# A change to a kernel

A Trainium2 kernel in raw Bass. Each change is traced through the code before it is run; then its result is given, and at the end why.

## The inputs

From the reference program:

~~~python
kernel_name = 'mk_gps_d1_gnn_r16_032e58'
~~~

The reference program's inputs, by name, type and shape:

~~~text
x: float32 [3125, 256]
src: int32 [103125]
dst: int32 [103125]
edge_type_8: int32 [103125]
L0_gnn_weights: float32 [3, 8, 256, 256]
L0_gnn_roots: float32 [3, 256, 256]
L0_gnn_biases: float32 [3, 256]
L0_mix_W_qkv: float32 [256, 384]
L0_mix_W_out: float32 [128, 256]
L0_mix_b_out: float32 [256]
L0_ffn_Wr: float32 [256, 8]
L0_ffn_br: float32 [8]
L0_ffn_ln_g: float32 [8, 256]
L0_ffn_ln_b: float32 [8, 256]
L0_ffn_W1: float32 [8, 256, 1024]
L0_ffn_b1: float32 [8, 1024]
L0_ffn_W2: float32 [8, 1024, 256]
L0_ffn_b2: float32 [8, 256]
~~~

## The kernel

This version passes the check below. Parts that the changes do not touch are left out, as marked.

~~~python
import concourse.bass as bass
from concourse import mybir
from collections import namedtuple
from contextlib import ExitStack
F32 = mybir.dt.float32
I32 = mybir.dt.int32
U32 = mybir.dt.uint32
ALU = mybir.AluOpType
ACT = mybir.ActivationFunctionType
AXX = mybir.AxisListType.X
P = 128
N_NODES, D = 3125, 256
KD = D // P
NT = -(-N_NODES // P)
NP = NT * P
LAST = N_NODES - (NT - 1) * P
TG = 5
# ... lines 18 to 22 left out
CH = 11
# ... lines 24 to 45 left out
PREP = dict(bias=1, turn=2, stage=4, qkv=6, qkv_out=9)
# ... lines 47 to 58 left out
EXP, HF = 8, 1024
HC = HF // P
TOPK = 2
SLOT_T = (TOPK * N_NODES + EXP * (P - 1)) // P
SLOT_T += SLOT_T % 2
SLOTS = SLOT_T * P
XS_T = SLOT_T + 3
# ... lines 66 to 72 stand in the diff
    ctx = ExitStack()
    with ctx:
        ctx.enter_context(nc.allow_non_contiguous_dma(reason="short bias and window columns"))
        def sb(name, shape, dt=F32):
            return ctx.enter_context(nc.sbuf_tensor(name, shape, dt))
# ... lines 78 to 84 stand in the diff
        ident = sb("ident", [P, P])
        ones = sb("ones", [P, P])
        zcol = sb("zcol", [P, 1])
        iota_w = sb("iota_w", [P, IOTA])
        stats = sb("stats", [P, NT, 6])
# ... lines 90 to 96 left out
        pad_pos = sb("pad_pos", [P, TOPK, NT])
        pos = sb("pos", [P, TOPK, NT], I32)
        flag = sb("flag", [P, 1], I32)
        arena = sb("arena", [P, ARENA])
        used = [0]
        def carve(n):
            a = arena[:, used[0]:used[0] + n]
            used[0] += n
            assert used[0] <= ARENA, used[0]
            return a
# ... lines 107 to 127 left out
        mark = used[0]
# ... lines 129 to 143 left out
        used[0] = mark
# ... lines 145 to 151 left out
        q_tile = wqkv_w[:, 3 * P:4 * P]
        mctx = wqkv_w[:, 4 * P:4 * P + D]
        wout_sb = carve(D)
        bout_sb = carve(D)
        nkmax = carve(1)
# ... lines 157 to 168 stand in the diff
        pr = carve(NT * EXP).rearrange("p (t e) -> p t e", t=NT)
        hit = [carve(NT * EXP).rearrange("p (t e) -> p t e", t=NT) for _ in range(TOPK)]
        chosen = carve(NT * EXP).rearrange("p (t e) -> p t e", t=NT)
        top = carve(NT * 8).rearrange("p (t e) -> p t e", t=NT)
        topi = carve(NT * 8).bitcast(U32).rearrange("p (t e) -> p t e", t=NT)
# ... lines 174 to 181 left out
        slot_exp = carve(XS_T).bitcast(I32)
        slot_expf = carve(XS_T)
        spos = carve(NT)
        ytok = carve(TG * D).rearrange("p (c n) -> p c n", c=TG)
        yT = carve(TG * KD * P).rearrange("p (c k n) -> p c k n", c=TG, k=KD)
        used[0] -= TG * KD * P
        before = carve(NT * EXP).rearrange("p (t e) -> p t e", t=NT)
        tile_cnt = carve(EXP * NT).rearrange("p (e t) -> p e t", t=NT)
        upto = carve(EXP * NT).rearrange("p (e t) -> p e t", t=NT)
# ... lines 191 to 204 stand in the diff
        NODE_BANK, TURN_BANK, ROUTER_BANK = 3, 4, 5
        PREP_BANKS, CTX_BANK, IOTA_BANK = (5, 6), 3, 7
        GEN_BANKS = ((0, 1), (2, 6))
        names = """edge_in gb_in wrel_in mixw_in ffw_in win_out win_in out_st
            const pads agg_clean src_made edges_made edge_turned edge_back viol_sum flag_set
            var_made sd_made xn_made
            ix_ready hot_ready tile_mm tile_add folded node_ready stage_full agg_zero node_mm hn_made
            rows_st hn_turned hT_made
            x_biased xrow_made x_turned x_staged h_staged qkv_mm qkv_out
# ... lines 214 to 229 stand in the diff
        def wait(eng, s, v):
            if isinstance(v, int) and v <= 0:
                return
            eng.wait_ge(S[s] if isinstance(s, str) else s, v)
        def wait_apart(eng, s, v):
            wait(eng, s, v)
            eng.nop(nofuse=True)
        def steps(eng, n, body):
            body(0)
            with eng.Fori(1, n) as i:
                body(i)
        def spans(eng, body):
            body(Span(0, -1, 0))
            with eng.Fori(0, PAIRS) as i:
# ... lines 244 to 247 left out
        def is_int(v, n):
            return isinstance(v, int) and v == n
# ... lines 250 to 273 left out
        def _(sp):
            sp.wait_ge(S["pads"], 1)
            for g in range(NG):
                full = min(TG * (g + 1), NT - 1)
                sp.dma_start(xtok[:, TG * g:full, :], x[TG * g * P:full * P, :].rearrange("(t p) d -> p t d", p=P)).then_inc(s_x[g], 16)
# ... lines 279 to 283 left out
            for g in range(NG):
                sp.wait_ge(S["xn_made"], g + 1)
                sp.dma_start(rows_dram[0].rearrange("(t p) c -> p t c", p=P)[:, TG * g:TG * (g + 1), :], hT_all[:, TG * g:TG * (g + 1), :]).then_inc(s_first[g], 16)
# ... lines 287 to 291 left out
            sp.dma_start(bout_sb, bout.rearrange("(o n) -> o n", o=1).to_broadcast([P, D])).then_inc(S["mixw_in"], 16)
            xs_tiles = xs_dram.rearrange("(t p) d -> p t d", p=P)
            sp.wait_ge(S["const"], 9)
            def zeros(n):
                return zrow[:, :].unsqueeze(1).to_broadcast([P, n, D])
            for l in range(LAYERS - 1):
                def store(t):
                    sp.wait_ge(S["hn_made"], NT * l + t + 1)
                    sp.dma_start(rows_of(l + 1, t), hn).then_inc(S["rows_st"], 16)
                    if l == 0:
                        sp.dma_start(xs_tiles[:, bass.ds(t * ZERO_T, ZERO_T), :], zeros(ZERO_T)).then_inc(S["zero_st"], 16)
                steps(sp, NT, store)
                if l == 0:
                    sp.dma_start(xs_tiles[:, NT * ZERO_T:XS_T, :], zeros(XS_T - NT * ZERO_T)).then_inc(S["zero_st"], 16)
                    sp.dma_start(ys_dram[SLOTS:XS_T * P, :].rearrange("(t p) d -> p t d", p=P), zeros(XS_T - SLOT_T)).then_inc(S["zero_st"], 16)
                sp.wait_ge(S["node_mm"], NT * (l + 1))
                layer_weights(l + 1)
# ... lines 309 to 359 stand in the diff
                    sp.dma_start(out[g * TG * P:(g + 1) * TG * P, :].rearrange("(t p) d -> p t d", p=P), xtok[:, g * TG:(g + 1) * TG, :]).then_inc(S["out_st"], 16)
                else:
                    sp.dma_start(out[g * TG * P:(NT - 1) * P, :].rearrange("(t p) d -> p t d", p=P), xtok[:, g * TG:NT - 1, :]).then_inc(S["out_st"], 16)
                    sp.dma_start(out[(NT - 1) * P:N_NODES, :], xtok[0:LAST, NT - 1, :]).then_inc(S["out_st"], 16)
            sp.wait_ge(S["out_st"], 16 * (NG + 1))
        @block.gpsimd
        def _(pool):
# ... lines 367 to 371 left out
            nc.gpsimd.memset(ident[:, :], 0.0).then_inc(S["const"], 1)
# ... lines 373 to 388 left out
            for l in range(LAYERS):
                if l > 0:
                    pool.wait_ge(S["rows_st"], 16 * NT * l)
                def gather(slot):
                    nc.gpsimd.indirect_dma_start(
                        out=gath[:, slot, :], out_offset=None, in_=rows_dram[l],
                        in_offset=bass.IndirectOffsetOnAxis(ap=idx_ring[:, slot:slot + 1], axis=0)).then_inc(s_gath[slot], 16)
# ... lines 396 to 418 left out
            pool.wait_ge(S["zero_st"], 16 * (NT + 2))
            pool.wait_ge(S["slots_made"], 1)
            for t in range(NT):
                for c in range(TOPK):
                    nc.gpsimd.indirect_dma_start(out=xs_dram, out_offset=bass.IndirectOffsetOnAxis(ap=pos[:, c, t:t + 1], axis=0),
                                                 in_=hT_all[:, t, :], in_offset=None).then_inc(S["scat_st"], 16)
            for c in range(2):
                pool.wait_ge(s_ys[c], 16 * (SLOT_T // 2))
            for g in range(NG):
                for c in range(TOPK):
                    b = (2 * g + c) % 4
                    if g >= 2:
                        pool.wait_ge(S["combined"], TOPK * TG * (g - 1))
                    for j in range(TG):
                        nc.gpsimd.indirect_dma_start(out=back[b][:, j, :], out_offset=None, in_=ys_dram,
                                                     in_offset=bass.IndirectOffsetOnAxis(ap=pos[:, c, g * TG + j:g * TG + j + 1], axis=0)).then_inc(s_back[b], 16)
        @block.scalar
        def _(act):
# ... lines 437 to 442 left out
            def edge_back(b, o, n0, n1):
                act.wait_ge(S["edge_turned"], b + 1)
                nc.scalar.copy(o[:, n0 * P:n1 * P], bank[b][:, 0:(n1 - n0) * P]).then_inc(S["edge_back"], 1)
# ... lines 446 to 457 left out
            def ring(l, s, a, half, n):
                q = CPS * s.m + a
                wait(act, "tile_mm", ETILES * l + (CH * (q - 1) if not isinstance(q, int) or q >= 2 else 0))
                nc.scalar.copy(idx_ring[:, CH * half:CH * half + n], idx_i[:, bass.ds(CH * q, n)]).then_inc(S["ix_ready"], 1)
            def h_stage(l, t):
# ... lines 463 to 467 left out
                nc.scalar.copy(hT, tile_of(hT_all, t)).then_inc(S["h_staged"], 1)
            def stage_in(l, t, at):
                h_stage(l, t)
                for k in range(KD):
                    wait(act, "node_ready", NT * l + t + 1)
                    wait_apart(act, "node_mm", NT * l + t)
                    nc.scalar.copy(aggst[:, k, :, :], agg[:, k, at:at + TC].rearrange("p (n r) -> p r n", r=REL)).then_inc(S["stage_full"], 1)
            def x_stage(t):
                wait(act, "x_turned", t + 1)
                wait_apart(act, "qkv_mm", t)
                nc.scalar.copy(xT, bank[PREP_BANKS[0]][:, 0:D]).then_inc(S["x_staged"], 1)
                nc.scalar.copy(tile_of(hT_all, t), bank[PREP_BANKS[0]][:, 0:D]).then_inc(S["x_staged"], 1)
            def qkv_back(t):
# ... lines 481 to 484 left out
                nc.scalar.copy(tile_of(vtok, t), b[:, 2 * P:3 * P]).then_inc(S["qkv_out"], 1)
            def q_stage(t):
                act.wait_ge(S["qkv_out"], NT)
                wait_apart(act, "mix_mm", t)
                nc.scalar.copy(q_tile, qT[:, bass.ds(t * P, P)]).then_inc(S["q_staged"], 1)
            def mix_exp():
                act.wait_ge(S["kmax_made"], 1)
                nc.scalar.activation(kT[:, 0:N_NODES], kT[:, 0:N_NODES], ACT.Exp, bias=nkmax, accum_out=ksum).then_inc(S["kexp_made"], 1)
# ... lines 493 to 497 left out
            def turned_back(l, t):
                wait_apart(act, "hn_turned", NT * l + t + 1)
                nc.scalar.copy(tile_of(hT_all, t), bank[TURN_BANK][:, 0:D]).then_inc(S["hT_made"], 1)
# ... lines 501 to 510 left out
            def y_back(t):
                wait(act, "y_turned", t + 1)
                wait_apart(act, "router_mm", t)
                nc.scalar.copy(turned_y, bank[TURN_BANK][:, 0:D].rearrange("p (k n) -> p k n", k=KD)).then_inc(S["y_out"], 1)
# ... lines 515 to 527 left out
            for l in range(LAYERS):
# ... lines 529 to 569 left out
                with act.Else():
# ... lines 571 to 577 left out
                    def chunk(g, q, h, n):
                        wait(act, "tile_mm", g * ETILES + 1 + (0 if is_int(q, 0) else CH * (q - 1)))
                        nc.scalar.copy(idx_ring[:, CH * h:CH * h + n], idx_i[:, bass.ds(CH * q, n)]).then_inc(S["ix_ready"], 1)
                    def general(t):
# ... lines 582 to 590 left out
                        for k in range(KD):
                            wait_apart(act, "node_ready", g + 1)
                            for h in range(2):
                                b = bank[GEN_BANKS[k][h]][:, :].rearrange("p (n r) -> p r n", r=REL)
                                m = nc.scalar.copy(aggst[:, k, :, h * P // 2:(h + 1) * P // 2], b)
# ... lines 596 to 599 left out
                    if l == 0:
                        general(0)
                        with act.Fori(1, NT) as t:
                            general(t)
                    else:
                        with act.Fori(0, NT) as t:
                            general(t)
# ... lines 607 to 636 stand in the diff
            def link(ins):
                chain[0] += 1
                ins.then_inc(S["chain_v"], 1)
                dve.wait_ge(S["chain_v"], chain[0])
# ... lines 641 to 644 left out
            nc.vector.scalar_tensor_tensor(out=e_code, in0=e_dstf, scalar=float(REL), in1=e_typ, op0=ALU.mult, op1=ALU.add)
# ... lines 646 to 650 left out
            link(nc.vector.tensor_scalar(e_win8, e_win, float(REL), None, ALU.mult))
            nc.vector.tensor_tensor(e_loc, e_code, e_win8.unsqueeze(2).to_broadcast([P, EC, P]), ALU.subtract).then_inc(S["edges_made"], 1)
            dve.wait_ge(S["edges_made"], 2)
            link(nc.vector.tensor_scalar(e_dstf, e_dstf, NO_NODE / 2, None, ALU.is_lt))
            link(nc.vector.scalar_tensor_tensor(out=e_dstf, in0=e_loc, scalar=float(WC), in1=e_dstf, op0=ALU.is_ge, op1=ALU.mult))
            link(nc.vector.tensor_reduce(out=e_viol[:, 0:1], in_=e_dstf.rearrange("p c n -> p (c n)"), op=ALU.add, axis=AXX))
# ... lines 657 to 669 left out
            nc.vector.tensor_tensor(e_viol[:, 0:1], e_viol[:, 0:1], e_viol[:, 2:3], ALU.add).then_inc(S["edges_made"], 1)
            for g in range(NG):
                dve.wait_ge(s_x[g], 16 if g < NG - 1 else 32)
                for t in range(TG * g, TG * (g + 1)):
                    last = nc.vector.bn_stats(stats[:, t, :], xtok[:, t, :])
            link(last)
            for t in range(NT):
                last = nc.vector.bn_aggr(mv[:, t, :], stats[:, t, :])
            link(last)
            nc.vector.tensor_scalar(mv[:, :, 1], mv[:, :, 1], EPS, None, ALU.add).then_inc(S["var_made"], 1)
# ... lines 680 to 697 left out
            def bias_in(t):
                wait(dve, "x_turned", t)
                nc.vector.tensor_scalar(xrow, tile_of(xtok, t), mv[:, bass.ds(t, 1), 0],
                                        rstd[:, bass.ds(t, 1)], ALU.subtract, ALU.mult).then_inc(S["xrow_made"], 1)
                wait(dve, "xrow_made", t + 1)
                nc.vector.tensor_tensor(tile_of(xtok, t), tile_of(xtok, t), bout_sb, ALU.add).then_inc(S["x_biased"], 1)
            def mix_max():
                dve.wait_ge(S["qkv_out"], NT)
                link(nc.vector.reduce_max(nkmax, kT[:, 0:N_NODES], AXX))
                nc.vector.tensor_scalar(nkmax, nkmax, -1.0, None, ALU.mult).then_inc(S["kmax_made"], 1)
# ... lines 708 to 710 left out
            def mix_context():
# ... lines 712 to 715 left out
                for h in range(HEADS):
                    r = slice(h * DH, (h + 1) * DH)
                    last = nc.vector.tensor_copy(ctxT[r, r], bank[CTX_BANK][r, r])
                last.then_inc(S["ctx_out"], 1)
                dve.wait_ge(S["mctx_mm"], 1)
                nc.vector.tensor_scalar(mctx, bank[PREP_BANKS[1]][:, 0:D], krec, None, ALU.mult).then_inc(S["mctx_out"], 1)
            def mix_node(t):
                wait(dve, "mix_mm", t + 1)
                nc.vector.tensor_tensor(tile_of(xtok, t), tile_of(xtok, t), bank[PREP_BANKS[0]][:, 0:D], ALU.add).then_inc(S["mix_add"], 1)
# ... lines 725 to 727 left out
            def x2_node(t):
                wait(dve, "xn2_made", t)
                wait(dve, "hn_made", NT * (LAYERS - 1) + t + 1)
                nc.vector.tensor_tensor(tile_of(xtok, t), tile_of(xtok, t), hn, ALU.add).then_inc(S["sg_add"], 1)
# ... lines 732 to 734 left out
                nc.vector.tensor_scalar(mv[:, 0, 1:2], mv[:, 0, 1:2], EPS, None, ALU.add).then_inc(S["x2_var"], 1)
            def y_node(t):
# ... lines 737 to 739 left out
                nc.vector.tensor_scalar(yrow, tile_of(xtok, t), mv[:, 0, 0:1], rstd[:, 0:1],
                                        ALU.subtract, ALU.mult).then_inc(S["y_made"], 1)
# ... lines 742 to 744 left out
                nc.vector.tensor_scalar(mv2[:, 0, 1:2], mv2[:, 0, 1:2], EPS, None, ALU.add).then_inc(S["x2_var"], 1)
            def xn2_node(t):
                wait(dve, "x2_sd", 2 * t + 2)
                norm_step(t, 6, nc.vector.reciprocal(rstd2[:, 0:1], rstd2[:, 0:1]))
                nc.vector.tensor_scalar(tile_of(hT_all, t), yrow, mv2[:, 0, 0:1],
                                        rstd2[:, 0:1], ALU.subtract, ALU.mult).then_inc(S["xn2_made"], 1)
# ... lines 751 to 755 left out
            def whole(l, t, odd, n):
                wait(dve, "tile_add", n)
                if odd:
                    k = (PAIRS + 1) * l + (t - 1) // 2 + 1 if isinstance(t, int) else (PAIRS + 1) * l + odd[0] + 1
                    nc.vector.tensor_tensor(agg[:, :, 0:WC], agg[:, :, 0:WC], agg[:, :, RC:RC + WC], ALU.add).then_inc(S["folded"], 1)
# ... lines 761 to 770 left out
            dve.wait_ge(S["agg_clean"], 1)
            dve.wait_ge(S["win_in"], 16)
            dve.wait_ge(S["mixw_in"], 48)
            for l in range(LAYERS):
# ... lines 775 to 784 stand in the diff
                    def hot(s, a, half, n):
                        q = CPS * s.m + a
                        nc.vector.tensor_tensor(
                            onehot[:, CH * half:CH * half + n, :],
                            bank[IOTA_BANK][:, 0:WC].unsqueeze(1).to_broadcast([P, n, WC]),
                            loc[:, bass.ds(CH * q, n)].unsqueeze(2).to_broadcast([P, n, WC]),
                            ALU.is_equal).then_inc(S["hot_ready"], 1)
                    def span(s):
# ... lines 793 to 799 left out
                        for a, tiles in chunks_of(s):
                            _, wins = nc.values_load_multi_w_load_instructions(
                                win_row[0:1, bass.ds(SPAN * s.m + CH * a, tiles)], engines=(dve.engine,), min_val=0, max_val=RC - REL,
                                skip_runtime_bounds_check_because="masked when they were made")
                            for j in range(tiles):
# ... lines 805 to 813 left out
                                nc.vector.tensor_tensor(acc, acc, bank[EDGE_BANKS[u % 3]][:, 0:KD * WC].rearrange("p (k n) -> p k n", k=KD),
                                                        ALU.add).then_inc(S["tile_add"], 1)
# ... lines 816 to 843 left out
                with dve.Else():
# ... lines 845 to 856 left out
                    def general(t):
                        g = NT * l + t
                        wait_apart(dve, "gen_base", (NT + 2) * l + t + 2)
                        with dve.Fori(0, ETILES) as n:
# ... lines 861 to 863 left out
                            nc.vector.tensor_tensor(gcol, code[:, bass.ds(n, 1)].to_broadcast([P, 2]), gbase, ALU.subtract).then_inc(S["gen_col"], 1)
# ... lines 865 to 868 left out
                        nc.vector.tensor_scalar(gbase, gbase, float(TC), None, ALU.add).then_inc(S["gen_base"], 1)
# ... lines 870 to 873 left out
                nc.vector.memset(zcol[:, :], 0.0).then_inc(S["layer_done"], 1)
            bc = lambda a: a.unsqueeze(2).to_broadcast([P, NT, EXP])
            dve.wait_ge(S["router_mm"], NT)
            link(nc.vector.tensor_copy(lg, bank[ROUTER_BANK][:, 0:NT * EXP].rearrange("p (t e) -> p t e", t=NT)))
            link(nc.vector.tensor_reduce(out=rmax, in_=lg, op=ALU.max, axis=AXX))
            nc.vector.tensor_tensor(lg, lg, bc(rmax), ALU.subtract).then_inc(S["router_in"], 1)
            dve.wait_ge(S["router_exp"], 1)
# ... lines 881 to 883 left out
            for t in range(NT):
                last = nc.vector.max(top[:, t, :], pr[:, t, :])
            link(last)
            for t in range(NT):
                last = nc.vector.max_index(topi[:, t, :], top[:, t, :], pr[:, t, :])
# ... lines 889 to 898 left out
            nc.vector.tensor_tensor(chosen, chosen, real, ALU.mult).then_inc(S["sel_made"], 1)
            dve.wait_ge(S["sel_mm"], 2)
            link(nc.vector.tensor_copy(before, bank[5][:, 0:NT * EXP].rearrange("p (t e) -> p t e", t=NT)))
            link(nc.vector.tensor_copy(tile_cnt, bank[6][:, 0:NT * EXP].rearrange("p (t e) -> p e t", t=NT)))
            for e in range(EXP):
                last = nc.vector.tensor_tensor_scan(upto[:, e, :], ones[:, 0:NT], tile_cnt[:, e, :], 0.0, ALU.mult, ALU.add)
            link(last)
            link(nc.vector.tensor_scalar(cnt_i, upto[:, :, NT - 1], float(P - 1), None, ALU.add))
            link(nc.vector.tensor_scalar(cnt_i, cnt_i, 7, None, ALU.arith_shift_right))
            link(nc.vector.tensor_copy(ntl, cnt_i))
            link(nc.vector.tensor_tensor_scan(tend, ones[:, 0:EXP], ntl, 0.0, ALU.mult, ALU.add))
            link(nc.vector.tensor_tensor(sbase, tend, ntl, ALU.subtract))
            link(nc.vector.tensor_scalar(sbase, sbase, float(P), None, ALU.mult))
            link(nc.vector.tensor_tensor(upto, upto, tile_cnt, ALU.subtract))
            link(nc.vector.tensor_tensor(upto, upto, sbase.unsqueeze(2).to_broadcast([P, EXP, NT]), ALU.add))
            link(nc.vector.tensor_tensor(before, before, upto.rearrange("p e t -> p t e"), ALU.add))
            for c in range(TOPK):
                link(nc.vector.tensor_tensor(lg, hit[c], before, ALU.mult))
                link(nc.vector.tensor_reduce(out=spos, in_=lg, op=ALU.add, axis=AXX))
                link(nc.vector.tensor_tensor(spos, spos, node_in[:, :], ALU.mult))
                ins = nc.vector.tensor_tensor(pos[:, c, :], spos, pad_pos[:, c, :], ALU.add)
                link(ins) if c == 0 else ins.then_inc(S["slots_made"], 1)
            link(nc.vector.tensor_tensor(past, iota_w[:, 0:XS_T].unsqueeze(2).to_broadcast([P, XS_T, EXP]),
# ... lines 922 to 955 stand in the diff
                    dve.wait_ge(s_back[b], 16 * TG * ((2 * g + c) // 4 + 1))
                    if c:
                        dve.wait_ge(S["combined"], TG * (2 * g + 1))
                    for j in range(TG):
                        t = g * TG + j
                        nc.vector.scalar_tensor_tensor(out=xtok[:, t, :], in0=back[b][:, j, :], scalar=top[:, t, c:c + 1],
                                                       in1=xtok[:, t, :], op0=ALU.mult, op1=ALU.add).then_inc(S["combined"], 1)
        @block.tensor
        def _(pe):
            pe.wait_ge(S["const"], 9)
            for b, (e, n0, n1, s, v) in enumerate(((e_srcf, 0, 4, "src_made", 1), (e_srcf, 4, EC, "src_made", 1),
# ... lines 967 to 969 left out
                for c in range(n0, n1):
                    m = nc.tensor.transpose(bank[b][:, (c - n0) * P:(c - n0 + 1) * P], e[:, c, :], ident[:, :])
# ... lines 972 to 976 left out
            def turn(b, rows, signal):
                for k in range(KD):
                    m = nc.tensor.transpose(bank[b][:, k * P:(k + 1) * P], rows[:, k * P:(k + 1) * P], ident[:, :])
                m.then_inc(S[signal], 1)
# ... lines 981 to 994 left out
            def mix_key(t):
                if t == 0:
                    pe.wait_ge(S["kexp_made"], 1)
                if t < NT:
# ... lines 999 to 1001 left out
                    nc.tensor.transpose(bank[PREP_BANKS[t % 2]][0:rows, 0:P], kT[:, t * P:t * P + rows], ident[:, :]).then_inc(S["k_turned"], 1)
# ... lines 1003 to 1040 left out
            def router(t):
# ... lines 1042 to 1045 left out
                nc.tensor.matmul(o, ones[0:1, :], br_sb[0:1, :], start=False, stop=True).then_inc(S["router_mm"], 1)
# ... lines 1047 to 1057 left out
            for l in range(LAYERS):
                final = l == LAYERS - 1
                pe.wait_ge(S["wrel_in"], 48 * (l + 1))
                if final:
                    pe.wait_ge(S["ffw_in"], 16 * FFW)
                outside = pe.value_load(flag[0:1, 0:1], min_val=0, max_val=1)
                with pe.If(outside < 1):
                    def span(s):
                        t = s.m - 1
                        pieces = LAST_PIECES if is_last(s) else PIECES
                        for a, tiles in chunks_of(s):
                            for j in range(tiles):
                                u = CH * a + j
                                n = ETILES * l + SPAN * s.m + u
                                slot = CH * half_of(s, a) + j
                                if j == 0:
                                    wait(pe, "hot_ready", CHUNKS * l + CPS * s.m + a + 1)
                                wait(pe, s_gath[slot], gathered(l, slot, turn_of(s, a)))
# ... lines 1076 to 1106 left out
                with pe.Else():
# ... lines 1108 to 1119 left out
                    def general(t):
# ... lines 1121 to 1126 left out
                        def tile(slot, n, turn):
                            pe.wait_ge(s_gath[slot], 16 * (fills(slot) * g + turn + 1))
                            pe.wait_ge(S["hot_ready"], g * ETILES + n + 2)
                            pe.nop(nofuse=True)
                            for k in range(KD):
                                for h in range(2):
                                    m = nc.tensor.matmul(bank[GEN_BANKS[k][h]][:, :], gath[:, slot, k * P:(k + 1) * P],
                                                         ghot[:, h * 512:(h + 1) * 512], start=False, stop=False)
                            m.then_inc(S["tile_mm"], 1)
                        with pe.Fori(0, CHUNKS // 2 - 1) as p:
# ... lines 1137 to 1147 left out
                        after_node(l, t)
                        if l == 1:
                            mix_node(t)
                    steps(pe, NT, general)
            pe.wait_ge(S["sel_made"], 1)
# ... lines 1153 to 1217 stand in the diff
def kernel(**inputs):
    import numpy as _np
    import concourse.bacc as _bacc
    from concourse import mybir as _mybir
# ... lines 1222 to 1224 left out
    for name in _INS:
        a = _np.ascontiguousarray(inputs[name])
        arrays[f"in_{name}_dram"] = a
        args.append(nc.dram_tensor(f"in_{name}_dram", a.shape, _mybir.dt.from_np(a.dtype), kind="ExternalInput").ap())
    args.append(nc.dram_tensor("out_0_dram", (N_NODES, D), _mybir.dt.float32, kind="ExternalOutput").ap())
# ... lines 1230 to 1232 left out
~~~

## The check

Each version is built for the chip and then run in the instruction-level simulator with its race detector on. The run must end, and the outputs must be finite and agree with the reference within bounds. A version can fail by a data race, a semaphore race, a deadlock, NaN or inf, wrong values, a read of memory that it has not written, or a refusal by the build. The simulator fills memory that was never written with NaN and refuses most reads of bytes that still belong to an earlier tile. The race detector takes semaphore waits and drains, with what follows from them, as order. Queue order serves between TensorE's matmuls and transposes, except in the row-tile case below; on another engine it does not order a compute instruction's write after an earlier compute instruction's read, whatever the distance. It also counts as data races, when nothing orders them, two engines on one PSUM bank and 32-partition quadrant, reads included; two matmuls from different row tiles of one tiling mode into one bank and quadrant; and two Pool instructions in which different Q7 cores both read or both write the same 16 partitions, the cores being counted from each operand's start partition. A wait on an engine's compute instruction covers its earlier compute instructions. Most reads of SBUF or PSUM bytes last written under another tensor's name are refused, padding included.

## Change 1, to the kernel above

~~~diff
--- before.py
+++ after.py
@@ -66,7 +66,8 @@
 ZERO_T = XS_T // NT
 EPS = 1e-5
 ARENA = 38300
-FFW = 2 * EXP + 3
+FFW = 3 * EXP + 2
+W2_LOW = 5
 IOTA = 512
 def gps_layer(nc, x, src, dst, etype, gw, groots, gbias, wqkv, wout, bout,
               Wr, br, ln_g, ln_b, W1, b1, W2, b2, out):
@@ -78,7 +79,6 @@
         rows_dram = [nc.dram_tensor(f"rows_dram{i}", (NP, D), F32).ap() for i in range(LAYERS)]
         xs_dram = nc.dram_tensor("xs_dram", (XS_T * P, D), F32).ap()
         ys_dram = nc.dram_tensor("ys_dram", (XS_T * P, D), F32).ap()
-        b1_dram = nc.dram_tensor("b1_dram", (EXP, HF), F32).ap()
         win_dram = nc.dram_tensor("win_dram", (EC * P,), I32).ap()
         xtok = sb("xtok", [P, NT, D])
         hT_all = sb("hT_all", [P, NT, D])
@@ -157,12 +157,15 @@
         ksum = carve(1)
         krec = carve(1)
         used[0] = 0
-        w2a = carve(EXP * HC * D).rearrange("p (q e n) -> p q (e n)", e=EXP, q=HC)
-        w1a = carve(EXP * KD * HF).rearrange("p (k e n) -> p k (e n)", e=EXP, k=KD)
+        w2q = [carve(EXP * D) for _ in range(W2_LOW)]
+        b2_all = carve(EXP * D)
+        w1s = [carve(KD * HF).rearrange("p (k n) -> p k n", k=KD) for _ in range(2)]
+        assert used[0] <= mark
+        used[0] = mark
+        w2q += [carve(EXP * D) for _ in range(HC - W2_LOW)]
         gcols = carve(EXP * KD).rearrange("p (e k) -> p e k", e=EXP)
-        bcols = carve(EXP * KD).rearrange("p (k e) -> p k e", e=EXP)
-        bsel = carve(EXP * KD * EXP).rearrange("p (e k f) -> p e k f", e=EXP, k=KD)
-        b1_sb = carve(HF)
+        bcols = carve(EXP * KD).rearrange("p (e k) -> p e k", e=EXP)
+        b1c = carve(EXP * HC).rearrange("p (e q) -> p e q", e=EXP)
         wr_sb = carve(KD * EXP).rearrange("p (k n) -> p k n", k=KD)
         br_sb = carve(EXP)
         lg = carve(NT * EXP).rearrange("p (t e) -> p t e", t=NT)
@@ -191,14 +194,11 @@
         past = carve(XS_T * EXP).rearrange("p (s e) -> p s e", s=XS_T)
         turned_y, yrow = yT[:, 1, :, :], ytok[:, 0, :]
         hflat = hT_all[:, :, :].rearrange("p t n -> p (t n)")
-        hrow = hflat[:, 0:HF]
-        hTq = hflat[:, HF:2 * HF].rearrange("p (q n) -> p q n", q=HC)
-        b1t = [hflat[:, (2 + i) * HF:(3 + i) * HF] for i in range(2)]
-        b2t = [hflat[:, 4 * HF + i * D:4 * HF + (i + 1) * D] for i in range(2)]
+        hTq = [hflat[:, i * HF:(i + 1) * HF].rearrange("p (q n) -> p q n", q=HC) for i in range(2)]
         xs = [ytok[:, i, :] for i in range(2)]
         orow = [ytok[:, 2 + i, :] for i in range(2)]
         xsT = [yT[:, i, :, :] for i in range(2)]
-        back = [w2a[:, q, 0:TG * D].rearrange("p (j d) -> p j d", j=TG) for q in range(4)]
+        back = [w2q[q][:, 0:TG * D].rearrange("p (j d) -> p j d", j=TG) for q in range(4)]
         ghot = onehot_w[:, 0:TC]
         bank = [ctx.enter_context(nc.psum_tensor(f"bank{i}", [P, 512], F32)) for i in range(8)]
         EDGE_BANKS = (0, 1, 2)
@@ -214,16 +214,16 @@
             kmax_made kexp_made k_turned k_out ctx_mm ctx_out mctx_mm mctx_out q_staged mix_mm mix_add
             gen_base gen_col
             sg_add x2_var x2_sd norm_step y_made y_turned y_out xn2_made
-            router_mm router_in router_exp layer_done bsel_made b1_mm b1_added b1_st sel_made sel_mm slots_made w_scaled zero_st
-            scat_st xs_turned xs_back hid_mm hid_pre hid_act hid_turned hid_back_v hid_back_s out_mm out_back
+            router_mm router_in router_exp layer_done sel_made sel_mm slots_made zero_st
+            scat_st b2_in xs_turned xs_back hid_mm hid_act out_mm out_back
             combined chain_v""".split()
         S = {n: ctx.enter_context(nc.semaphore(n)) for n in names}
         s_gath = [ctx.enter_context(nc.semaphore(f"gath{j}")) for j in range(SLOTS_G)]
         s_first = [ctx.enter_context(nc.semaphore(f"first_st{g}")) for g in range(NG)]
         s_x = [ctx.enter_context(nc.semaphore(f"x_in{g}")) for g in range(NG)]
-        s_wexp = [ctx.enter_context(nc.semaphore(f"w{c}_in")) for c in (1, 2)]
+        s_w1 = [ctx.enter_context(nc.semaphore(f"w1_in{c}")) for c in range(2)]
+        s_w2 = ctx.enter_context(nc.semaphore("w2_in"))
         s_xs = [ctx.enter_context(nc.semaphore(f"xs_in{c}")) for c in range(2)]
-        s_bias = [ctx.enter_context(nc.semaphore(f"bias_in{c}")) for c in range(2)]
         s_ys = [ctx.enter_context(nc.semaphore(f"ys_out{c}")) for c in range(2)]
         s_back = [ctx.enter_context(nc.semaphore(f"back_in{c}")) for c in range(4)]
         block = ctx.enter_context(nc.Block())
@@ -309,51 +309,43 @@
             sp.wait_ge(S["mix_add"], NT)
             for e in range(EXP):
                 sp.dma_start(gcols[:, e, :], ln_g[e].rearrange("(k p) -> p k", p=P)).then_inc(S["ffw_in"], 16)
-                sp.dma_start(bcols[:, :, e], ln_b[e].rearrange("(k p) -> p k", p=P)).then_inc(S["ffw_in"], 16)
+                sp.dma_start(bcols[:, e, :], ln_b[e].rearrange("(k p) -> p k", p=P)).then_inc(S["ffw_in"], 16)
+                sp.dma_start(b1c[:, e, :], b1[e].rearrange("(q p) -> p q", p=P)).then_inc(S["ffw_in"], 16)
             sp.dma_start(wr_sb, Wr.rearrange("(k p) n -> p k n", p=P)).then_inc(S["ffw_in"], 16)
             sp.dma_start(br_sb[0:1, :], br.rearrange("(o n) -> o n", o=1)).then_inc(S["ffw_in"], 16)
-            sp.dma_start(b1_sb[0:EXP, :], b1).then_inc(S["ffw_in"], 16)
-            blocks = [(k, e) for k in range(KD) for e in range(EXP)]
-            early = [b for b in blocks if EXP * HC * D + (b[0] * EXP + b[1]) * HF >= mark]
-            for part in (early, [b for b in blocks if b not in early]):
-                if part is not early:
+            for q in [*range(W2_LOW, HC), *range(W2_LOW)]:
+                if q == 0:
                     sp.wait_ge(S["layer_done"], LAYERS)
-                for k, e in part:
-                    sp.dma_start(w1a[:, k, e * HF:(e + 1) * HF], W1[e, k * P:(k + 1) * P, :]).then_inc(s_wexp[0], 16)
-            for q in range(HC):
-                sp.dma_start(w2a[:, q, :].rearrange("p (e n) -> p e n", e=EXP),
-                             W2.rearrange("e (q p) n -> q p e n", p=P)[q]).then_inc(s_wexp[1], 16)
-            sp.wait_ge(S["b1_added"], 2)
-            sp.dma_start(b1_dram, b1_sb[0:EXP, :]).then_inc(S["b1_st"], 16)
-            sp.wait_ge(S["b1_st"], 16)
+                sp.dma_start(w2q[q].rearrange("p (e n) -> p e n", e=EXP), W2.rearrange("e (q p) n -> q p e n", p=P)[q]).then_inc(s_w2, 16)
+            sp.dma_start(b2_all, b2.rearrange("(o e) n -> o (e n)", o=1).to_broadcast([P, EXP * D])).then_inc(S["b2_in"], 16)
+            def slot_rows(a, s):
+                return a.rearrange("(t p) d -> p t d", p=P)[:, bass.ds(s, 1), :].rearrange("p o d -> p (o d)")
+            def load_weights(s, c):
+                e = sp.value_load(slot_exp[0:1, bass.ds(s, 1)], min_val=0, max_val=EXP - 1)
+                for k in range(KD):
+                    sp.dma_start(w1s[c][:, k, :], W1[bass.ds(e, 1), k * P:(k + 1) * P, :].rearrange("o p n -> p (o n)")).then_inc(s_w1[c], 16)
             sp.wait_ge(S["slots_made"], 2)
+            for c in range(2):
+                load_weights(c, c)
             sp.wait_ge(S["scat_st"], 16 * TOPK * NT)
-            def load_rows(s, c):
-                sp.dma_start(xs[c], xs_dram.rearrange("(t p) d -> p t d", p=P)[:, bass.ds(s, 1), :].rearrange("p o d -> p (o d)")).then_inc(s_xs[c], 16)
-            def load_bias(s, c):
-                e = sp.value_load(slot_exp[0:1, bass.ds(s, 1)], min_val=0, max_val=EXP - 1)
-                sp.dma_start(b1t[c], b1_dram[bass.ds(e, 1), :].to_broadcast([P, HF])).then_inc(s_bias[c], 16)
-                sp.dma_start(b2t[c], b2[bass.ds(e, 1), :].to_broadcast([P, D])).then_inc(s_bias[c], 16)
             for c in range(2):
-                load_rows(c, c)
-                load_bias(c, c)
-            sp.wait_ge(S["xs_turned"], 1)
-            load_rows(2, 0)
-            def feed(i):
+                sp.dma_start(xs[c], slot_rows(xs_dram, c)).then_inc(s_xs[c], 16)
+            def feed(i, more):
                 for c in range(2):
                     s = 2 * i + c
-                    sp.wait_ge(S["xs_turned"], s + 2)
-                    load_rows(s + 3, 1 - c)
+                    if more:
+                        sp.wait_ge(S["xs_turned"], s + 1)
+                        sp.dma_start(xs[c], slot_rows(xs_dram, s + 2)).then_inc(s_xs[c], 16)
+                        sp.wait_ge(S["hid_mm"], 2 * s + 2)
+                        load_weights(s + 2, c)
                     sp.wait_ge(S["out_back"], s + 1)
-                    sp.dma_start(ys_dram[0:SLOTS, :].rearrange("(t p) d -> p t d", p=P)[:, bass.ds(s, 1), :].rearrange("p o d -> p (o d)"), orow[c]).then_inc(s_ys[c], 16)
-                    load_bias(s + 2, c)
-            feed(0)
-            with sp.Fori(1, SLOT_T // 2) as i:
-                feed(i)
+                    sp.dma_start(slot_rows(ys_dram[0:SLOTS, :], s), orow[c]).then_inc(s_ys[c], 16)
+            feed(0, True)
+            with sp.Fori(1, SLOT_T // 2 - 1) as i:
+                feed(i, True)
+            feed(SLOT_T // 2 - 1, False)
             for c in range(2):
                 sp.wait_ge(s_ys[c], 16 * (SLOT_T // 2))
-                sp.wait_ge(s_xs[c], 16 * (SLOT_T // 2 + 2 - c))
-                sp.wait_ge(s_bias[c], 32 * (SLOT_T // 2 + 1))
             for g in range(NG):
                 sp.wait_ge(S["combined"], TOPK * TG * (g + 1))
                 if g < NG - 1:
@@ -607,30 +599,22 @@
                 act.nop(nofuse=True)
             act.wait_ge(S["router_in"], 1)
             nc.scalar.activation(pr, lg, ACT.Exp).then_inc(S["router_exp"], 1)
-            act.wait_ge(S["b1_mm"], 2)
-            for e in range(EXP):
-                nc.scalar.activation(w1a[:, 1, e * HF:(e + 1) * HF], w1a[:, 1, e * HF:(e + 1) * HF], ACT.Copy,
-                                     scale=gcols[:, e, 1:2]).then_inc(S["w_scaled"], 1)
-            def rows_back(n, c):
-                act.wait_ge(S["xs_turned"], n + 1)
-                nc.scalar.copy(xsT[c], bank[0][:, 0:D].rearrange("p (k n) -> p k n", k=KD)).then_inc(S["xs_back"], 1)
-            rows_back(0, 0)
-            rows_back(1, 1)
-            def gelu(s):
+            def gelu(n, c, turn):
+                e = act.value_load(slot_exp[0:1, bass.ds(n, 1)], min_val=0, max_val=EXP - 1)
+                if turn is not None:
+                    act.wait_ge(S["out_mm"], turn)
                 for h in range(2):
-                    act.wait_ge(S["hid_pre"], 2 * s + h + 1)
-                    nc.scalar.activation(hrow[:, h * 512:(h + 1) * 512], hrow[:, h * 512:(h + 1) * 512], ACT.Gelu).then_inc(S["hid_act"], 1)
-            def slot(i):
+                    act.wait_ge(S["hid_mm"], 2 * n + h + 1)
+                    for q in range(HC // 2):
+                        m = nc.scalar.activation(hTq[c][:, h * HC // 2 + q, :], bank[1 + 2 * c + h][:, q * P:(q + 1) * P], ACT.Gelu,
+                                                 bias=b1c[:, bass.ds(e, 1), h * HC // 2 + q])
+                    m.then_inc(S["hid_act"], 1)
+            act.wait_ge(S["slots_made"], 2)
+            gelu(0, 0, None)
+            gelu(1, 1, None)
+            with act.Fori(1, SLOT_T // 2) as i:
                 for c in range(2):
-                    s = 2 * i + c
-                    act.wait_ge(S["hid_turned"], 2 * s + 2)
-                    nc.scalar.copy(hTq[:, HC // 2:HC, :], bank[4][:, :].rearrange("p (q n) -> p q n", q=HC // 2)).then_inc(S["hid_back_s"], 1)
-                    rows_back(s + 2, c)
-                    gelu(s + 1)
-            gelu(0)
-            slot(0)
-            with act.Fori(1, SLOT_T // 2) as i:
-                slot(i)
+                    gelu(2 * i + c, c, 2 * i + c - 1)
         @block.vector
         def _(dve):
             chain = [0]
@@ -775,10 +759,6 @@
                 final = l == LAYERS - 1
                 if final:
                     dve.wait_ge(S["ffw_in"], 16 * FFW)
-                    link(nc.vector.memset(bsel, 0.0))
-                    for e in range(EXP):
-                        last = nc.vector.tensor_copy(bsel[:, e, :, e], bcols[:, :, e])
-                    last.then_inc(S["bsel_made"], 1)
                 outside = dve.value_load(flag[0:1, 0:1], min_val=0, max_val=1)
                 links = chain[0]
                 with dve.If(outside < 1):
@@ -922,34 +902,32 @@
                                          tend.unsqueeze(1).to_broadcast([P, XS_T, EXP]), ALU.is_ge))
             link(nc.vector.tensor_reduce(out=slot_expf, in_=past, op=ALU.add, axis=AXX))
             nc.vector.tensor_scalar(slot_exp, slot_expf, float(EXP - 1), None, ALU.min).then_inc(S["slots_made"], 1)
-            for h in range(2):
-                dve.wait_ge(S["b1_mm"], h + 1)
-                o = b1_sb[0:EXP, h * 512:(h + 1) * 512]
-                nc.vector.tensor_tensor(o, o, bank[4 if h == 0 else 3][0:EXP, :], ALU.add).then_inc(S["b1_added"], 1)
-            for e in range(EXP):
-                nc.vector.tensor_scalar(w1a[:, 0, e * HF:(e + 1) * HF], w1a[:, 0, e * HF:(e + 1) * HF], gcols[:, e, 0:1], None,
-                                        ALU.mult).then_inc(S["w_scaled"], 1)
-            def hidden_in(s, c, n_bias):
-                dve.wait_ge(s_bias[c], n_bias)
-                wait(dve, "hid_turned", 2 * s)
-                for h in range(2):
-                    dve.wait_ge(S["hid_mm"], 2 * s + h + 1)
-                    nc.vector.tensor_tensor(hrow[:, h * 512:(h + 1) * 512], bank[1 + h][:, :], b1t[c][:, h * 512:(h + 1) * 512],
-                                            ALU.add).then_inc(S["hid_pre"], 1)
-            def slot(i):
+            def scaled_rows(n, c):
+                e = dve.value_load(slot_exp[0:1, bass.ds(n, 1)], min_val=0, max_val=EXP - 1)
+                dve.wait_ge(S["xs_turned"], n + 1)
+                if not (isinstance(n, int) and n < 2):
+                    dve.wait_ge(S["hid_mm"], 2 * n - 2)
+                for k in range(KD):
+                    m = nc.vector.tensor_scalar(xsT[c][:, k, :], bank[0][:, k * P:(k + 1) * P], gcols[:, bass.ds(e, 1), k],
+                                                bcols[:, bass.ds(e, 1), k], ALU.mult, ALU.add)
+                m.then_inc(S["xs_back"], 1)
+            def slot(i, more):
                 for c in range(2):
                     s = 2 * i + c
-                    dve.wait_ge(S["hid_turned"], 2 * s + 1)
-                    nc.vector.tensor_copy(hTq[:, 0:HC // 2, :], bank[3][:, :].rearrange("p (q n) -> p q n", q=HC // 2)).then_inc(S["hid_back_v"], 1)
-                    hidden_in(s + 1, 1 - c, (i + c) * 32 + 32)
+                    if more:
+                        scaled_rows(s + 2, c)
+                    e = dve.value_load(slot_exp[0:1, bass.ds(s, 1)], min_val=0, max_val=EXP - 1)
                     dve.wait_ge(S["out_mm"], s + 1)
                     wait(dve, s_ys[c], i * 16)
-                    nc.vector.tensor_tensor(orow[c], bank[5 + c][:, 0:D], b2t[c], ALU.add).then_inc(S["out_back"], 1)
-            dve.wait_ge(S["scat_st"], 16 * TOPK * NT)
-            hidden_in(0, 0, 32)
-            slot(0)
-            with dve.Fori(1, SLOT_T // 2) as i:
-                slot(i)
+                    nc.vector.tensor_tensor(orow[c], bank[5 + c][:, 0:D], b2_all[:, bass.ds(e * D, D)], ALU.add).then_inc(S["out_back"], 1)
+            dve.wait_ge(S["slots_made"], 2)
+            dve.wait_ge(S["b2_in"], 16)
+            scaled_rows(0, 0)
+            scaled_rows(1, 1)
+            slot(0, True)
+            with dve.Fori(1, SLOT_T // 2 - 1) as i:
+                slot(i, True)
+            slot(SLOT_T // 2 - 1, False)
             for g in range(NG):
                 for c in range(TOPK):
                     b = (2 * g + c) % 4
@@ -1153,65 +1131,45 @@
             flat = chosen.rearrange("p t e -> p (t e)")
             nc.tensor.matmul(bank[5][:, 0:NT * EXP], tri[:, :], flat, start=True, stop=True).then_inc(S["sel_mm"], 1)
             nc.tensor.matmul(bank[6][:, 0:NT * EXP], ones[:, :], flat, start=True, stop=True).then_inc(S["sel_mm"], 1)
-            def fold(h):
-                pe.wait_ge(s_wexp[0], 16 * KD * EXP)
-                pe.wait_ge(S["bsel_made"], 1)
-                for e in range(EXP):
+            def turn_rows(n, c, load):
+                wait(pe, "xs_back", n)
+                pe.wait_ge(s_xs[c], 16 * load)
+                turn(0, xs[c], "xs_turned")
+            def hidden(n, c, load):
+                pe.wait_ge(S["xs_back"], n + 1)
+                pe.wait_ge(s_w1[c], 32 * load)
+                for q in range(HC):
+                    o = bank[1 + 2 * c + q // 4][:, q % 4 * P:(q % 4 + 1) * P]
                     for k in range(KD):
-                        m = nc.tensor.matmul(bank[4 if h == 0 else 3][0:EXP, :], bsel[:, e, k, :],
-                                             w1a[:, k, e * HF + h * 512:e * HF + (h + 1) * 512],
-                                             start=e == 0 and k == 0, stop=e == EXP - 1 and k == KD - 1)
-                m.then_inc(S["b1_mm"], 1)
-            for h in range(2):
-                fold(h)
-            def turn_rows(s, c):
-                wait(pe, "xs_back", s)
-                pe.wait_ge(s_xs[c], 16)
-                for k in range(KD):
-                    m = nc.tensor.transpose(bank[0][:, k * P:(k + 1) * P], xs[c][:, k * P:(k + 1) * P], ident[:, :])
-                m.then_inc(S["xs_turned"], 1)
-            def hidden(s, c):
+                        m = nc.tensor.matmul(o, w1s[c][:, k, q * P:(q + 1) * P], xsT[c][:, k, :], start=k == 0, stop=k == KD - 1)
+                    if q % 4 == 3:
+                        m.then_inc(S["hid_mm"], 1)
+            def outer(s, c):
                 e = pe.value_load(slot_exp[0:1, bass.ds(s, 1)], min_val=0, max_val=EXP - 1)
-                pe.wait_ge(S["xs_back"], s + 1)
-                for h in range(2):
-                    wait(pe, "hid_pre", 2 * s + h - 1)
-                    for k in range(KD):
-                        m = nc.tensor.matmul(bank[1 + h][:, :], xsT[c][:, k, :], w1a[:, k, bass.ds(e * HF + h * 512, 512)],
-                                             start=k == 0, stop=k == KD - 1)
-                    m.then_inc(S["hid_mm"], 1)
-            def slot(i):
+                wait(pe, "out_back", s - 1)
+                for q in range(HC):
+                    if q % 4 == 0:
+                        wait_apart(pe, "hid_act", 2 * s + q // 4 + 1)
+                    m = nc.tensor.matmul(bank[5 + c][:, 0:D], hTq[c][:, q, :], w2q[q][:, bass.ds(e * D, D)],
+                                         start=q == 0, stop=q == HC - 1)
+                m.then_inc(S["out_mm"], 1)
+            def slot(i, more):
                 for c in range(2):
                     s = 2 * i + c
-                    for h in range(2):
-                        pe.wait_ge(S["hid_act"], 2 * s + h + 1)
-                        wait(pe, "hid_back_s" if h else "hid_back_v", s)
-                        for q in range(HC // 2):
-                            m = nc.tensor.transpose(bank[3 + h][:, q * P:(q + 1) * P], hrow[:, h * 512 + q * P:h * 512 + (q + 1) * P], ident[:, :])
-                        m.then_inc(S["hid_turned"], 1)
-                    hidden(s + 1, 1 - c)
-                    pe.wait_ge(S["xs_back"], s + 2)
-                    pe.wait_ge(s_xs[c], i * 16 + 32)
-                    for k in range(KD):
-                        m = nc.tensor.transpose(bank[0][:, k * P:(k + 1) * P], xs[c][:, k * P:(k + 1) * P], ident[:, :])
-                    m.then_inc(S["xs_turned"], 1)
-                    e = pe.value_load(slot_exp[0:1, bass.ds(s, 1)], min_val=0, max_val=EXP - 1)
-                    pe.wait_ge(S["hid_back_v"], s + 1)
-                    pe.wait_ge(S["hid_back_s"], s + 1)
-                    wait(pe, "out_back", s - 1)
-                    for q in range(HC):
-                        m = nc.tensor.matmul(bank[5 + c][:, 0:D], hTq[:, q, :], w2a[:, q, bass.ds(e * D, D)],
-                                             start=q == 0, stop=q == HC - 1)
-                    m.then_inc(S["out_mm"], 1)
+                    if more or c == 0:
+                        hidden(s + 1, 1 - c, i + 1 + c)
+                    if more:
+                        turn_rows(s + 2, c, i + 2)
+                    outer(s, c)
             pe.wait_ge(S["slots_made"], 2)
-            pe.wait_ge(S["w_scaled"], 2 * EXP)
-            pe.wait_ge(S["b1_added"], 2)
-            pe.wait_ge(s_wexp[1], 16 * HC)
-            turn_rows(0, 0)
-            turn_rows(1, 1)
-            hidden(0, 0)
-            slot(0)
-            with pe.Fori(1, SLOT_T // 2) as i:
-                slot(i)
+            turn_rows(0, 0, 1)
+            turn_rows(1, 1, 1)
+            hidden(0, 0, 1)
+            pe.wait_ge(s_w2, 16 * HC)
+            slot(0, True)
+            with pe.Fori(1, SLOT_T // 2 - 1) as i:
+                slot(i, True)
+            slot(SLOT_T // 2 - 1, False)
 _INS = ["x", "src", "dst", "edge_type_8", "L0_gnn_weights", "L0_gnn_roots", "L0_gnn_biases", "L0_mix_W_qkv",
         "L0_mix_W_out", "L0_mix_b_out", "L0_ffn_Wr", "L0_ffn_br", "L0_ffn_ln_g", "L0_ffn_ln_b",
         "L0_ffn_W1", "L0_ffn_b1", "L0_ffn_W2", "L0_ffn_b2"]
~~~

### Trace

1. The diff in order.
- FFW becomes 3·8+2 = 26, and W2_LOW = 5 is new.
- `b1_dram` goes.
- The arena is re-laid: `w2q` is 5 pieces low and 3 above `mark`, `b2_all` and two `w1s` are low, `bcols` is relaid, `b1c` is new, and `bsel` and `b1_sb` go.
- `hTq` becomes two buffers in `hT_all`; `back` moves to `w2q[0..3]`.
- Semaphores `s_w1`, `s_w2`, `b2_in` replace the fold, bias and turn-back ones.
- SP loads W1 per slot.
- ACT applies Gelu from banks 1–4 with bias.
- DVE scales the turned rows from bank 0 and adds b2 by expert.
- PE makes the hidden layer already transposed in banks 1–4 and the output in 5/6.

2. Is there space? Low part: 5·2048 + 2048 + 2·2048 = 16384 columns, guarded by `assert used[0] <= mark`. `mark` is set by left-out lines. The old layout put 32768 + 16 + 16 + 128 + 1024 = 33952 columns before `wr_sb`; the new one puts mark + 6144 + 16 + 16 + 64. The tail is unchanged, so it fits for mark from 16384 to 27712. The old `early` test, comparing 16384 + 1024·i with `mark`, suits a mark there, but its value is not printed. This stays a small open risk.

3. Is anything alive under the moved buffers? The columns above `mark` are loaded after `sp.wait_ge(S["mix_add"], NT)`, the same point at which old early W1 blocks filled whole 1024-column pieces there. `q_tile`, `mctx` and `wout_sb` have their last reads before `mix_add`. Low pieces come after q reaches 0 in `[5,6,7,0,...]`, where `layer_done` is waited; `b2_all` and `w1s` are loaded later still. `lg`, `yT` and their neighbours slide down; PE and DVE wait for `ffw_in`, issued after `mix_add`, before using them, and ACT's `y_back` waits on PE's `y_turned`. The names at lines 145–151 are left out, so a sliver just above `mark` rests on those.

4. Count of `ffw_in`: 8·(gcols, bcols, b1c) = 24, plus `wr_sb` and `br_sb` = 26 = FFW. The total is waited, so shared increments are harmless. `mix_add` is fed by `if l == 1`, and the final layer needs `ffw_in`. The last layer must be later than 1 in the passing code; the diff does not alter that dependency.

5. Does ACT see `b1c`? It never waits `ffw_in` in printed lines. It waits `slots_made` 2, which DVE raises after its own `dve.wait_ge(S["ffw_in"], 16 * FFW)`, so the order carries over. `slot_exp` is written by the instruction that makes `slots_made` 2, and SP, ACT, DVE and PE all wait for 2 before their `value_load`. `b2_all` is read only by DVE, after `b2_in` 16. PE waits `s_w2` at 16·8 = 128 for eight DMAs before the first `outer`.

6. `xsT` lies over `before` (200 columns), `tile_cnt`, `upto` and `past` (XS_T = 59, so 472). Could DVE overwrite a live one? Its `dve.wait_ge(S["slots_made"], 2)` follows the last reader of `past` and `before`. Those bytes are dead by then.

7. `hTq` covers `hT_all` columns 0–2047, which the scatter reads. ACT's first write needs `hid_mm` 1. That needs `xs_back` 1, then `xs_turned`, then PE's `s_xs[0]` 16, whose DMA SP issues after `scat_st` 16·2·25. The removed direct wait on DVE is replaced by this chain.

8. Layout of the arithmetic. `hidden`: stationary W1 [128 inputs, 128 hidden], moving `xsT` [128 inputs, 128 tokens], result [hidden, tokens]. The bias `b1c[:, e, q]` is one value per hidden partition, loaded `(q p) -> p q`. The index `h * HC // 2 + q` is 4h+q. Then `hTq` [hidden, tokens] against `w2q[q]` gives [tokens, D]. The LN gain and shift are applied per input partition as x·g+b, so the fold of `ln_b` through W1 is no longer needed. The two pointer scalars are both fp32, and the input is one PSUM tensor. All legal.

9. PSUM bits: in banks 1–4 each q group (k = 0, 1) finishes before the next `start`, which clears bits but keeps data. `outer` runs its eight matmuls together in bank 5+c. No group is open across another's start in its bank.

10. First trips on PE: turn 0 into bank 0; turn 1 waits `xs_back` 1; hidden 0 waits `xs_back` 1 and `s_w1[0]` 32. Slot 0: hidden 1 (`xs_back` 2, `s_w1[1]` 32), turn 2 (`xs_back` 2, `s_xs[0]` 32), outer 0; then hidden 2 (`s_w1[0]` 64), turn 3, outer 1. SP loads xs 2 after `xs_turned` 1 and W1 for slot 2 after `hid_mm` 2, both before `out_back` 1. DVE slot 0 scales rows 2 (`xs_turned` 3, `hid_mm` 2), then awaits `out_mm` 1. Everything asked for is issued earlier or by an unblocked engine.

11. Can hidden n overwrite banks ACT still reads for n−2? There is no direct wait in `hidden`. `outer(n-2)` precedes it on PE and waits `hid_act` up to 2(n−2)+2: for n = 2, 2. It closes there. Within a slot ACT reads bank 1+2c while PE writes the next bank. Bank 5+c: outer s waits `out_back` s−1, covering slot s−2.

12. `hTq[c]` reuse: gelu n waits `out_mm` n−1, so outer n−2 is done. `xsT[c]`: scaling n waits `hid_mm` 2n−2, which is slot n−2 entire. `orow[c]` waits `s_ys[c]` 16·i. `w1s[c]` is reloaded only after `hid_mm` 2s+2.

13. Middle trip i = 10, c = 1, s = 21: PE hidden 22 asks load 12 on `s_w1[0]`, 384; slots 0, 2, …, 22 make 12 loads of 32. Turn 23 asks `s_xs[1]` 192, twelve loads. The next load is issued only after PE passed the current wait, so no mixed increments meet it.

14. End: SLOT_T = 56. SP's last loading trip i = 26 loads slots 54 and 55. Trip 27: PE hidden(55, 1, 28), needing 896 = 28·32, then outer 54 and outer 55. ACT reaches n = 55 in `Fori(1, 28)`. DVE consumes 54 and 55. Each `s_ys` gets 28·16, which SP and Pool wait for. The dropped final `s_xs` waits are covered, as PE waits for every one of those loads, and `s_bias` is gone together with its loads.

15. `back` in `w2q[0..3]` takes 1280 of 2048 columns. Pool writes it after all `s_ys`, which follow every `out_back` and hence every `outer` read.

16. Forecast: no fault is found. The riskiest new access is PE's rewrite of banks 1–4 and ACT's write into `hTq`, closed by `wait_apart(pe, "hid_act", 2 * s + q // 4 + 1)` and `act.wait_ge(S["out_mm"], turn)`. What remains is the unprinted value of `mark`, guarded by an assert. A pass is expected.

Verdict before the run: it passes the check (chance of passing: 85 in 100).

### Result

The version passed the check. It also gave the right result on a Trainium2 chip.

## Why change 1 passed

A near version failed with a data race:

~~~text
RaceCondition: Single-core race (core 0)
READ(arena) without proper synchronization with prior op WRITE(arena) which is DVE instruction #3423, but this READ is only synchronized with DVE instructions through #3422.
Prior Instruction I-11276 : DVE TensorScalarPtr wait:S[chain_v]>=74 out=[dt.int32@arena_set+32629:[[38300, 128], [1, 59]]] in=[dt.float32@arena_set+32688:[[38300, 128], [1, 59]], 7] op0=AluOpType.min reverse0=False op1=AluOpType.bypass reverse1=False apply_transpose=False is_tensor_scalar_addr=False is_scalar_tensor_tensor=False is_tensor_tensor_scan=False negate_second_output=False  update:S[slots_made]++1
[cut]
~~~

From that version to this one:

~~~diff
--- before.py
+++ after.py
@@ -921,4 +921,5 @@
                     wait(dve, s_ys[c], i * 16)
                     nc.vector.tensor_tensor(orow[c], bank[5 + c][:, 0:D], b2_all[:, bass.ds(e * D, D)], ALU.add).then_inc(S["out_back"], 1)
+            dve.wait_ge(S["slots_made"], 2)
             dve.wait_ge(S["b2_in"], 16)
             scaled_rows(0, 0)
~~~

The riskiest new access is on DVE itself. The change makes it read the expert number, `e = dve.value_load(slot_exp[0:1, bass.ds(n, 1)], ...)`, shortly after its own `nc.vector.tensor_scalar(slot_exp, slot_expf, float(EXP - 1), None, ALU.min)`. The older kernel had no such DVE read in its feed-forward loop.

That write carries `.then_inc(S["slots_made"], 1)` instead of going through `link`, so nothing in the chain waits for it. The line that orders it is `dve.wait_ge(S["slots_made"], 2)`.

The near version lacks exactly that line. Its message names the prior write as DVE instruction #3423, `op0=AluOpType.min`, 59 int32 columns at 32629, updating `slots_made`. The read is synchronized only through #3422, which fits the last `link` before it. The reader's name is cut; it is likely the `value_load` in `scaled_rows(0, 0)`, since SP, ACT and PE each wait for 2.

The deciding rule is in the message: the read needs synchronization with #3423. The Trainium skill's VectorE page agrees that a same-engine read after write needs a semaphore. Its PSUM page adds that the sequencer waits only for dispatch of prior engine instructions.

Other new hazards close too: `hid_act` protects banks 1 to 4, `out_mm` protects the reuse of `hTq`, and `hid_mm` protects `xsT` and `w1s`.

The trace in hindsight. The forecast was right. Step 5 decided it: it listed DVE among the engines that wait for `slots_made` 2 before `value_load`. It did not single out the same-engine hazard, and step 16 ranked PE's bank rewrite and ACT's `hTq` write as riskiest instead.

Step 6 is false in "`xsT` lies over ... `past`": `xsT` is 512 columns, covering `before` (200), `tile_cnt` (200) and 112 of `upto`; `past` starts at least 600 columns in.

Steps 2 and 3 rested on the unprinted `mark` and lines 145–151, and step 4 inferred that the last layer comes after 1 from the fact that the older kernel passes. The pass settles the space assert and shows no conflict there in the simulator.

To carry over. When a change makes an engine `value_load` a table that the same engine has just computed, check that it waits on the semaphore of the last write or of a later compute instruction of that engine, or drains, especially where that write signals others and skips the engine's own chain.
